# A change to a kernel

A Trainium2 kernel in raw Bass. Each change is traced through the code before it is run; then its result is given, and at the end why.

## The inputs

From the reference program:

~~~python
kernel_name = 'mk_gnn_preln_d4_gnn_r32_cd8cd6'
~~~

The reference program's inputs, by name, type and shape:

~~~text
x: float32 [3125, 128]
src: int32 [100000]
dst: int32 [100000]
edge_attr_16: float32 [100000, 16]
edge_attr_3: float32 [100000, 3]
L0_gnn_W_msg1: float32 [259, 128]
L0_gnn_b_msg1: float32 [128]
L0_gnn_W_msg2: float32 [128, 128]
L0_gnn_b_msg2: float32 [128]
L0_gnn_W_gate: float32 [256, 128]
L0_gnn_b_gate: float32 [128]
L0_gnn_W_upd1: float32 [256, 128]
L0_gnn_b_upd1: float32 [128]
L0_gnn_W_upd2: float32 [128, 128]
L0_gnn_b_upd2: float32 [128]
L0_gnn_ln_gamma: float32 [128]
L0_gnn_ln_beta: float32 [128]
L1_gnn_Ws: float32 [5, 128, 128]
L1_gnn_bs: float32 [5, 128]
L1_gnn_ews: float32 [5, 128, 16]
L1_gnn_ebs: float32 [5, 128]
L2_gnn_W1: float32 [128, 256]
L2_gnn_a1_src: float32 [256]
L2_gnn_a1_dst: float32 [256]
L2_gnn_b1: float32 [256]
L2_gnn_W2: float32 [256, 128]
L2_gnn_a2_src: float32 [128]
L2_gnn_a2_dst: float32 [128]
L2_gnn_b2: float32 [128]
L3_gnn_W: float32 [128, 128]
L3_gnn_att: float32 [4, 64]
~~~

## The kernel

This version passes the check below. Parts that the changes do not touch are left out, as marked.

~~~python
import concourse.bass as bass
from concourse import mybir
from contextlib import ExitStack
N, D, E = 3125, 128, 100000
P = 125
NT = N // P
EP = 128
ET = 4
CE = EP * ET
NC = 196
TILES = NC * ET
WD = 25
NW = N // WD
STEPS = NC + NW - 1
HP = NC // 2
FAR = 2048
KEYS = NT * WD
HOT = KEYS + 1
HALF_N = N // 2
AW = 1 + 16
# ... lines 21 to 24 left out
MW = AW + D
# ... lines 26 to 36 left out
RMAX = bass.bass_isa.ReduceOp.max
class Serial:
    def __init__(self, eng, sem, base=0):
        self.eng, self.sem, self.base, self.n = eng, sem, base, 0
    def __call__(self, ins):
        self.n += 1
        ins.then_inc(self.sem, 1)
        self.eng.wait_ge(self.sem, self.base + self.n)
# ... lines 45 to 48 left out
def prepare(nc, t, a, keep):
    with ExitStack() as ctx:
        sb = lambda n, s, d: ctx.enter_context(nc.sbuf_tensor("A_" + n, s, d))
        pb = lambda n, s, d: ctx.enter_context(nc.psum_tensor("A_" + n, s, d))
        sem = lambda n: ctx.enter_context(nc.semaphore("A_" + n))
        two = lambda n, s, d: [sb(f"{n}{u}", s, d) for u in range(2)]
# ... lines 55 to 62 left out
        hT = two("hT", [D, 4 * P], F32)
        w, b1 = sb("w", [D, 2 * D], F32), sb("b1", [P, D], F32)
        wc, wp = sb("wc", [3, D], F32), sb("wp", [3, 3, D], BF16)
        p_out, q_f = two("p_out", [P, 4, D], F32), sb("q_f", [P, 4, D], F32)
        q_part = [two(f"q_part{m}_", [P, 4, D], BF16) for m in range(3)]
# ... lines 68 to 73 left out
        step_id, left = sb("step_id", [EP, STEPS], F32), sb("left", [HP, 2, STEPS], F16)
# ... lines 75 to 79 left out
        (wloads, wc_in, feat_in, src_in, dst_in, last_in, iotas, chain, var_ready, std_ready, shift_ready, h_ready, hT_ps, hT_ready, pq_ps,
         p_ready, q_based, q_hi, q_rest, q_mid, q_ready, left_ready, cnt_ready, row_ready, row_stored, leave_ready, leave_stored,
         stored, tabled, zeroed, feat_hi, feat_rest, feat_mid, feat_lo, feat_stored, wp_ready, pad_stored) = (sem(n) for n in (
            "wloads", "wc_in", "feat_in", "src_in", "dst_in", "last_in", "iotas", "chain", "var_ready", "std_ready", "shift_ready",
            "h_ready", "hT_ps", "hT_ready", "pq_ps", "p_ready", "q_based", "q_hi", "q_rest", "q_mid", "q_ready", "left_ready", "cnt_ready",
            "row_ready", "row_stored", "leave_ready", "leave_stored", "stored", "tabled", "zeroed", "feat_hi", "feat_rest", "feat_mid",
            "feat_lo", "feat_stored", "wp_ready", "pad_stored"))
        x_in = [sem(f"x_in{u}") for u in range(B)]
        pq_stored = [sem(f"pq_stored{u}") for u in range(2)]
        h_stored = [sem(f"h_stored{u}") for u in range(B)]
# ... lines 90 to 94 left out
        def _(sp):
# ... lines 96 to 104 left out
            for g in range(G):
# ... lines 106 to 108 left out
                sp.wait_ge(p_ready, g + 1)
# ... lines 110 to 115 left out
            for m in range(3):
                sp.dma_start(t["Q"][m, N:N + 3 * WD, :], q_part[m][(G - 1) % 2][0:3 * WD, 0, :]).then_inc(pad_stored, 16)
# ... lines 118 to 125 left out
        def _(pool):
            i = nc.gpsimd.iota
            kw = dict(allow_small_or_imprecise_dtypes=True)
            i(edges_of[:, :], pattern=[[WD, NW - 1]], base=WD, channel_multiplier=0, **kw).then_inc(iotas, 1)
            i(step_id[:, :], pattern=[[1, STEPS]], base=0, channel_multiplier=0, **kw).then_inc(iotas, 1)
# ... lines 131 to 133 left out
            i(keep["iota_d"][:, :], pattern=[[1, WD]], base=0, channel_multiplier=0, **kw).then_inc(iotas, 1)
# ... lines 135 to 138 left out
        def _(act):
# ... lines 140 to 147 left out
            def feature(f):
# ... lines 149 to 151 left out
                nc.scalar.copy(feat_p[0][:], feat[:]).then_inc(feat_hi, 1)
                act.wait_ge(feat_rest, f + 1)
                nc.scalar.copy(feat_p[1][:], feat[:]).then_inc(feat_mid, 1)
# ... lines 155 to 165 left out
            def norm_tiles(g):
                i0, n = groups[g]
                act.wait_ge(shift_ready, g + 1)
                for q in range(n):
                    j = i0 + q
                    nc.scalar.activation(h[g % B][:, q, :], h[g % B][:, q, :], ACT.Relu, bias=dev[:, 1, j:j + 1], scale=dev[:, 0, j:j + 1]).then_inc(h_ready, 1)
            def p_tiles(g):
# ... lines 173 to 176 left out
                nc.scalar.copy(p_out[g % 2][:, 0:n, :], psP[g % 2][:, 0:n, :]).then_inc(p_ready, 1)
            def q_parts(g):
                n = groups[g][1]
                act.wait_ge(q_based, g + 1)
                nc.scalar.copy(q_part[0][g % 2][:, 0:n, :], q_f[:, 0:n, :]).then_inc(q_hi, 1)
                act.wait_ge(q_rest, g + 1)
                nc.scalar.copy(q_part[1][g % 2][:, 0:n, :], q_f[:, 0:n, :]).then_inc(q_mid, 1)
# ... lines 184 to 195 left out
            for g in range(G):
# ... lines 197 to 199 left out
                if g < 4:
                    for s in (2 * g, 2 * g + 1):
                        nc.scalar.copy(CT[:, 2 * s * N:2 * (s + 1) * N].bitcast(F32), zero_from).then_inc(zeroed, 1)
# ... lines 203 to 215 left out
            nc.scalar.copy(room[:, 0:N], zero_from).then_inc(zeroed, 1)
            nc.scalar.copy(room[:, N:(3 * N + 1) // 2], zero_from[:, 0:(N + 1) // 2]).then_inc(zeroed, 1)
            act.wait_ge(zeroed, 10)
        @block.tensor
        def _(pe):
            pe.wait_ge(left_ready, 1)
            for q in range(2):
                last = nc.tensor.matmul(psC[:, 0:STEPS], ones[:], left[:, q, :], start=q == 0, stop=q == 1)
            last.then_inc(cnt_ready, 1)
            def turn(g):
                i0, n = groups[g]
                if g >= 2:
                    pe.wait_ge(hT_ready, g - 1)
                for q in range(n):
                    pe.wait_ge(h_ready, i0 + q + 1)
                    last = nc.tensor.transpose(psT[g % 2][:, q * P:(q + 1) * P], h[g % B][:, q, :], keep["ident32"][0:P, 0:P])
# ... lines 232 to 234 left out
            for g, (i0, n) in enumerate(groups):
                if g + 1 < G:
                    turn(g + 1)
                pe.wait_ge(hT_ready, g + 1)
                if g >= 2:
                    pe.wait_ge(p_ready, g - 1)
# ... lines 241 to 247 left out
        def _(dve):
# ... lines 249 to 261 left out
            def spread(g):
# ... lines 263 to 266 left out
                v.scalar_tensor_tensor(out=dev[:, 1, c], in0=mv[:, c, 0], scalar=-1.0, in1=dev[:, 0, c], op0=ALU.mult, op1=ALU.mult).then_inc(shift_ready, 1)
            def turned(g):
# ... lines 269 to 272 left out
                v.tensor_copy(hT[g % 2][:, 0:w_], psT[g % 2][:, 0:w_]).then_inc(hT_ready, 1)
# ... lines 274 to 286 left out
            def windows(of, scale, shift):
                link(v.tensor_scalar(win[:], of, scale, shift, ALU.mult, ALU.add))
                link(v.tensor_scalar(win[:], win[:], ROUND, None, ALU.add))
                link(v.tensor_scalar(win[:], win[:], -ROUND, None, ALU.add))
            four = lambda x: x.rearrange("p (c t) -> p c t", t=ET)
            key, place = keep["ab"][:, :, 0:ET], keep["ab"][:, :, ET:2 * ET]
            def identities():
                dve.wait_ge(iotas, 5)
                link(v.tensor_copy(keep["ident32"][:], keep["iota_lo"]))
                link(v.tensor_scalar(keep["ident32"][:], keep["ident32"][:], keep["rowid"][:], None, ALU.is_equal))
                link(v.tensor_copy(keep["ident16"][:], keep["ident32"][:]))
# ... lines 298 to 311 left out
            def weight_parts():
# ... lines 313 to 317 left out
                for n in range(2):
                    last = v.tensor_scalar(third[:, n:n + 1], keep["rowid"][:], float(WD * (n + 1)), float(-WD), ALU.is_ge, ALU.mult)
                link(last)
                link(v.tensor_tensor(keep["rowmod"][:], keep["rowid"][:], third[:, 0:1], ALU.add))
                link(v.tensor_tensor(keep["rowmod"][:], keep["rowmod"][:], third[:, 1:2], ALU.add))
            def step_tables():
                dve.wait_ge(cnt_ready, 1)
                link(v.tensor_tensor(keep["far"][:], step_id[:], psC[:, 0:STEPS], ALU.subtract))
                link(v.tensor_copy(keep["chunk_of"], psC[96:97, 0:STEPS]))
                link(v.memset(keep["same"][0:WD, :], 0.0))
                link(v.tensor_tensor(keep["same"][0:WD, 1:STEPS], keep["far"][0:WD, 1:STEPS], keep["far"][0:WD, 0:STEPS - 1], ALU.is_equal))
                link(v.tensor_scalar(keep["base"][0:3 * WD, :], keep["far"][0:3 * WD, :], float(WD), float(-HALF_N), ALU.mult, ALU.add))
                link(v.tensor_scalar(keep["far"][:], keep["far"][:], float(FAR), None, ALU.mult))
            def feature(f):
                dve.wait_ge(feat_hi, f + 1)
                v.tensor_tensor(feat[:], feat[:], feat_p[0][:], ALU.subtract).then_inc(feat_rest, 1)
                dve.wait_ge(feat_mid, f + 1)
                v.tensor_tensor(feat_p[2][:], feat[:], feat_p[1][:], ALU.subtract).then_inc(feat_lo, 1)
            def edge_tables():
                dve.wait_ge(dst_in, 32)
                dve.wait_ge(src_in, 16)
                windows(dst[:], 1.0 / WD, -12.0 / WD)
                link(v.scalar_tensor_tensor(out=place, in0=four(win[:]), scalar=float(FAR - WD), in1=four(dst[:]), op0=ALU.mult, op1=ALU.add))
                dve.wait_ge(row_stored, 32)
                windows(keep["src"][:], 1.0 / P, -62.0 / P)
                link(v.scalar_tensor_tensor(out=keep["lo"][:], in0=win[:], scalar=float(-P), in1=keep["src"][:], op0=ALU.mult, op1=ALU.add))
                v.scalar_tensor_tensor(out=key, in0=four(win[:]), scalar=float(WD), in1=place, op0=ALU.mult, op1=ALU.add).then_inc(tabled, 1)
            for g in range(2):
                statistics(g)
                spread(g)
            identities()
            leaves()
            dve.wait_ge(wloads, 32)
            turned(0)
            for g in range(G):
                if g + 2 < G:
                    statistics(g + 2)
                    spread(g + 2)
                if g + 1 < G:
                    turned(g + 1)
                q_first(g)
                q_second(g)
                if g == 0:
                    weight_parts()
                    step_tables()
                if 1 <= g <= 3:
                    feature(g - 1)
                if g == 4:
                    edge_tables()
def edge_loop(nc, t, a, keep):
    with ExitStack() as ctx:
        sb = lambda n, s, d: ctx.enter_context(nc.sbuf_tensor("B_" + n, s, d))
        pb = lambda n, s, d: ctx.enter_context(nc.psum_tensor("B_" + n, s, d))
        sem = lambda n: ctx.enter_context(nc.semaphore("B_" + n))
# ... lines 372 to 377 stand in the diff
        rel = two("rel", [EP, 2 * ET], F32)
        hot_m, hot_lo = two("hot_m", [EP, ET, HOT], F16), two("hot_lo", [EP, ET, EP], F16)
        hot_d = [sb(f"hot_d{u}", [EP, ET, WD], F32) for u in range(V)]
        place, qw = two("place", [KQ, V * CE], F16), two("qw", [K, V, D], BF16)
        hT = [sb(f"hT{u}", [K, CE], BF16) for u in range(V)]
# ... lines 383 to 389 stand in the diff
        four_in = [sem(f"four_in{u}") for u in range(2)]
# ... lines 391 to 398 stand in the diff
        def window(k, c):
            if isinstance(k, int) and k == 0:
                return 0
            return nc.s_assert_within(k - c, 0, NW - 1, skip_runtime_bounds_check_because="each step before this one left a chunk or a window, so the step less its chunk is its window")
        def ahead(c, c0):
            return nc.s_assert_within(c - c0, 0, V - 1, skip_runtime_bounds_check_because="a step leaves at most one chunk, and the fourth step has three before it")
        def steps(eng, body):
            for u in range(U):
                body(u, u, 0)
            with eng.Fori(1, STEPS // U - 1) as i:
                for u in range(U):
                    body(i * U + u, u, i)
            for u in range(U):
                body(STEPS - U + u, u, STEPS // U - 1)
        def chunk(eng, k):
            return eng.value_load(keep["chunk_of"][0:1, bass.ds(k, 1)], min_val=0, max_val=NC - 1)
        @block.sync
        def _(sp):
            for u in range(2):
                for s in range(V):
                    sp.dma_start(qw[u][KQ:K, s, :], t["wq"]).then_inc(fixed, 16)
            def body(k, u, i):
                f, b = u % V, u // V
                c = chunk(sp, k)
                if f == 0:
                    sp.wait_ge(q_ps, k + V)
                    sp.wait_ge(attr_used, k + V)
                    sp.dma_start(place[b][:], row_v[:, bass.ds(c * CE, V * CE)].broadcast_to([KQ, V * CE])).then_inc(four_in[b], 16)
                    w0 = window(k, c)
                    for m in range(3):
                        q_rows = t["Q"][m, bass.ds(w0 * WD, V * WD), :].rearrange("(w r) n -> r w n", r=WD)
                        sp.dma_start(qw[b][m * WD:(m + 1) * WD, :, :], q_rows).then_inc(four_in[b], 16)
                    sp.dma_start(attr[b][:], a["attr16"][:, bass.ds(c, V), :, :]).then_inc(four_in[b], 16)
                sp.wait_ge(q_ps, k + 5)
                sp.dma_start(hT[f][KQ:K, :], feat_v[:, bass.ds(c * CE, CE)]).then_inc(feat_in[f], 16)
            steps(sp, body)
        @block.gpsimd
        def _(pool):
            for c in range(NC):
                if c >= RING:
                    gone = pool.value_load(keep["leave"][0:1, c - RING:c - RING + 1], min_val=0, max_val=STEPS - 1)
                    pool.wait_ge(pre_ready, gone + 3)
                    pool.sem_inc(go, 1)
                for q in range(ET):
                    nc.gpsimd.indirect_dma_start(
                        out=pg[:, c % RING, q, :], out_offset=None, in_=t["P"],
                        in_offset=bass.IndirectOffsetOnAxis(ap=keep["src"][:, c * ET + q:c * ET + q + 1], axis=0),
                    ).then_inc(landed[c % 2], 16)
                if c:
                    pool.wait_ge(landed[(c - 1) % 2], 16 * ET * ((c - 1) // 2 + 1))
                    pool.sem_inc(p_ready, 1)
            pool.wait_ge(landed[(NC - 1) % 2], 16 * ET * ((NC - 1) // 2 + 1))
            pool.sem_inc(p_ready, 1)
        @block.vector
        def _(dve):
# ... lines 454 to 462 stand in the diff
            chunks = {}
            def prepare_step(k, u, i):
                b, f, j = u % 2, u % V, u // V
                c = chunks[u] = chunk(dve, k)
                v.tensor_scalar(rel[b][:], keep["ab"][:, bass.ds(c, 1), :].squeeze(1), keep["far"][:, bass.ds(k, 1)], None, ALU.subtract).then_inc(rel_ready, 1)
                if f == 0:
                    chunks["first"] = c
                    dve.wait_ge(four_in[j], i * 80 + 80)
                at = 0 if f == 0 else ahead(c, chunks["first"])
                dve.wait_ge(feat_in[f], i * 32 + j * 16 + 16)
                v.tensor_scalar(hT[f][0:KQ, :], place[j][:, bass.ds(at * CE, CE)], keep["base"][0:KQ, bass.ds(k, 1)], keep["rowmod"][0:KQ, :], ALU.subtract, ALU.is_equal).then_inc(hT_ready, 1)
                v.tensor_copy(msg[f][:, :, 1:AW], attr[j][:, bass.ds(at, 1), :, :].squeeze(1)).then_inc(attr_used, 1)
                v.tensor_tensor(hot_lo[b][:], keep["iota_lo"].unsqueeze(1).broadcast_to([EP, ET, EP]),
                                keep["lo"][:, bass.ds(c * ET, ET)].unsqueeze(2).broadcast_to([EP, ET, EP]), ALU.is_equal)
                dve.wait_ge(rel_ready, k + 1)
                for q in range(ET):
                    last = v.tensor_scalar(hot_m[b][:, q, :], keep["iota_key"][:], rel[b][:, q:q + 1], None, ALU.is_equal)
                dve.wait_ge(g_ps, k + 1)
                v.tensor_tensor(hot_d[f][:], keep["iota_d"][:].unsqueeze(1).broadcast_to([EP, ET, WD]),
                                rel[b][:, ET:2 * ET].unsqueeze(2).broadcast_to([EP, ET, WD]), ALU.is_equal).then_inc(hot_ready, 1)
            def add(k, u, i):
                b, f = u % 2, u % V
                c = chunks[u]
# ... lines 486 to 503 stand in the diff
            act.wait_ge(primed, 1)
            chunks = {}
# ... lines 506 to 516 stand in the diff
            def body(k, u, i):
                b, f = u % 2, u % V
                c = chunks[u] = chunk(act, k)
# ... lines 520 to 535 stand in the diff
        def _(pe):
            pe.sem_inc(q_ps, 2 * V)
            pe.sem_inc(c_ps, 4)
            pe.sem_inc(g_ps, 4)
            pe.wait_ge(fixed, 32 * V)
            pe.wait_ge(primed, 1)
            chunks = {}
            def query(k, u):
                b, f, j = u % 2, u % V, u // V
                c = chunks[u] = chunk(pe, k)
                if f == 0:
                    chunks["first"] = c
                at = 0 if f == 0 else ahead(f + chunks["first"], c)
                pe.wait_ge(hT_ready, k + 1)
                pe.wait_ge(pre_ready, k + 1)
                for q in range(ET):
                    last = nc.tensor.matmul(psE[b][:, q, :], hT[f][:, q * EP:(q + 1) * EP], qw[j][:, bass.ds(at, 1), :].squeeze(1), start=True, stop=True)
                last.then_inc(q_ps, 1)
            def counts(k, u):
                b = u % 2
                pe.wait_ge(hot_ready, k + 1)
                for s in range(2):
                    s0, n = s * HALF[0], HALF[s]
                    pe.wait_ge(c_out, k * 2 + s + 1)
                    for q in range(ET):
                        nc.tensor.matmul(psC[b][s][:, 0:n * WD], hot_lo[b][:, q, :], hot_m[b][:, q, s0 * WD:(s0 + n) * WD], start=q == 0, stop=False)
            def carry(k, u):
                b = u % 2
                w = window(k, chunks[u])
                for s in range(2):
                    s0, n = s * HALF[0], HALF[s]
                    pe.wait_ge(c_out, k * 2 + s + 3)
                    nc.tensor.matmul(psC[b][s][:, 0:n * WD], keep["ident16"][:], CT[:, s0:s0 + n, bass.ds(w * WD, WD)], start=False, stop=True).then_inc(c_ps, 1)
# ... lines 569 to 578 stand in the diff
                    chunks[0] = chunks["first"] = chunk(pe, k)
                counts(k, u)
                if not (isinstance(k, int) and k == STEPS - 1):
                    query(k + 1, (u + 1) % U)
                if not (isinstance(k, int) and k == 0):
                    sum_up(k - 1, (u + U - 1) % U)
                carry(k, u)
            steps(pe, body)
            sum_up(STEPS - 1, U - 1)
def node_update(nc, t, a, keep):
    with ExitStack() as ctx:
        sb = lambda n, s, d: ctx.enter_context(nc.sbuf_tensor("C_" + n, s, d))
        pb = lambda n, s, d: ctx.enter_context(nc.psum_tensor("C_" + n, s, d))
        sem = lambda n: ctx.enter_context(nc.semaphore("C_" + n))
        two = lambda n, s, d: [sb(f"{n}{u}", s, d) for u in range(2)]
        GC = 4 * P
        groups = [(g, min(4, NT - g)) for g in range(0, NT, 4)]
        G = len(groups)
        CT = keep["CT"]
        ha, ext, deg = keep["ha"], keep["ext"], keep["deg"]
        wh, ws = sb("wh", [D, 2, D], F32), sb("ws", [D, 2, D], F32)
        bm2, wd, wu2 = sb("bm2", [D, 1], F32), sb("wd", [1, 2, D], F32), sb("wu2", [D, D], F32)
        bg, bu1, bu2 = sb("bg", [D, 1], F32), sb("bu1", [D, 1], F32), sb("bu2", [D, 1], F32)
        gamma, beta = sb("gamma", [P, D], F32), sb("beta", [P, D], F32)
        h = two("h", [P, 4, D], F32)
        x_all = sb("x", [P, NT, D], F32)
        x = [x_all[:, i0:i0 + n, :] for i0, n in groups]
        hT, gate, new = two("hT", [D, GC], F32), two("gate", [D, GC], F32), two("new", [D, GC], F32)
        s, sT, degT = two("s", [P, 4, MW], F32), sb("sT", [D, GC], F32), two("degT", [1, GC], F32)
        up = sb("up", [D, GC], F32)
        wm2, wa, wm2T = new[1][:, 0:D], new[1][:, D:3 * D].rearrange("p (k n) -> p k n", n=D), up[:, 0:D]
        part, cols = sb("part", [P, 4, AW], BF16), sb("cols", [P, 4, 2 * E0], F32)
        stats, mv, dev = sb("stats", [P, 2, 4, 6], F32), sb("mv", [P, 2, 4, 2], F32), sb("dev", [P, 2, 4, NT], F32)
        psH, psS, psU, psG, psV = (pb(n, [D, 512], F32) for n in ("psH", "psS", "psU", "psG", "psV"))
        psX = pb("psX", [EB, 512], F32)
        psO = [pb(f"psO{u}", [P, 4, D], F32) for u in range(2)]
        (loads, wT_ps, wT_out, w_ps, w_out, turned, hT_out, u_ps, g_ps, up_out, gate_out, v_ps, new_ready, back_ps, shift1, normed1,
         x_based, x_ready, shift2, h_ready, chain, diag, sT_out, eT_out, x_in, x_stored, var1, std1, var2, std2, biases, cols_ready, pchain) = (sem(n) for n in (
            "loads", "wT_ps", "wT_out", "w_ps", "w_out", "turned", "hT_out", "u_ps", "g_ps", "up_out", "gate_out", "v_ps", "new_ready",
            "back_ps", "shift1", "normed1", "x_based", "x_ready", "shift2", "h_ready", "chain", "diag", "sT_out", "eT_out", "x_in", "x_stored", "var1", "std1", "var2", "std2", "biases", "cols_ready", "pchain"))
        s_in = [sem(f"s_in{u}") for u in range(2)]
        h_in = [sem(f"h_in{u}") for u in range(2)]
        block = ctx.enter_context(nc.Block())
        def tiles(ap, g):
            i0, n = groups[g]
            return rows(ap)[:, i0:i0 + n, :]
        @block.sync
        def _(sp):
            def load(g):
                if g >= 2:
                    sp.wait_ge(turned, g - 1)
                sp.dma_start(h[g % 2][:, 0:groups[g][1], :], tiles(t["h"], g)).then_inc(h_in[g % 2], 16)
                sp.dma_start(s[g % 2][:, 0:groups[g][1], :], tiles(t["S"][0:N, :], g)).then_inc(s_in[g % 2], 16)
# ... lines 632 to 646 left out
        def _(pool):
# ... lines 648 to 655 left out
            def edge_parts(g):
# ... lines 657 to 660 left out
                sums, hi = s[g % 2][:, 0:n, 0:AW], part[:, 0:n, :]
                out = lambda b, m: cols[:, 0:n, b + 1 + m * AW:b + 1 + (m + 1) * AW]
                for b in (0, E0):
                    last = p.tensor_copy(cols[:, 0:n, b:b + 1], sums[:, :, 0:1])
                link(last)
                link(p.tensor_scalar(deg[:, i0:i0 + n], s[g % 2][:, 0:n, 0], 1.0, None, ALU.add))
                link(p.tensor_copy(sums[:, :, 0:1], deg[:, i0:i0 + n].unsqueeze(2)))
                for m in range(3):
                    link(p.tensor_copy(hi, sums))
                    if m < 2:
                        p.tensor_tensor(sums, sums, hi, ALU.subtract)
# ... lines 672 to 687 left out
        def _(pe):
            pe.wait_ge(loads, 16 * 7)
            nc.tensor.transpose(psV[:, 0:D], wm2, keep["ident32"][:]).then_inc(wT_ps, 1)
            pe.wait_ge(wT_out, 1)
            nc.tensor.matmul(psU[:, 0:2 * D], wm2T, new[1][:, D:3 * D], start=True, stop=True)
            nc.tensor.matmul(psG[0:1, 0:2 * D], bm2[:], new[1][:, D:3 * D], start=True, stop=True).then_inc(w_ps, 1)
            def turn(g):
# ... lines 695 to 703 left out
                for q in range(groups[g][1]):
                    c = slice(q * P, (q + 1) * P)
                    nc.tensor.transpose(psH[:, c], h[g % 2][:, q, :], keep["ident32"][0:P, 0:P])
                    nc.tensor.transpose(psS[:, c], s[g % 2][:, q, AW:MW], keep["ident32"][0:P, 0:P])
                    last = nc.tensor.transpose(psX[:, c], cols[:, q, 0:EB], keep["ident32"][0:P, 0:P])
                last.then_inc(turned, 1)
            def products(g):
# ... lines 711 to 714 left out
                for ps, k, out, done in ((psU, 1, up_out, u_ps), (psG, 0, gate_out, g_ps)):
# ... lines 716 to 719 left out
                    nc.tensor.matmul(ps[:, 0:w], wd[:, k, :], degT[g % 2][:, 0:w], start=False, stop=True).then_inc(done, 1)
# ... lines 721 to 726 left out
            def back(g):
# ... lines 728 to 732 left out
                for q in range(groups[g][1]):
                    last = nc.tensor.transpose(psO[g % 2][:, q, :], new[g % 2][:, q * P:(q + 1) * P], keep["ident32"][:])
# ... lines 735 to 744 left out
        def _(act):
# ... lines 746 to 750 left out
            def take(g):
# ... lines 752 to 755 left out
                if g >= 2:
                    act.wait_ge(g_ps, g - 1)
                    act.wait_ge(new_ready, g - 1)
                nc.scalar.copy(hT[g % 2][:, 0:w], psH[:, 0:w]).then_inc(hT_out, 1)
                nc.scalar.copy(degT[g % 2][:, 0:w], psX[0:1, 0:w])
                i0 = groups[g][0]
                b, c0 = (0, i0 * P) if i0 < EARLY_T else (E0, (i0 - EARLY_T) * P)
                nc.scalar.copy(ext[b:b + EP3, c0:c0 + w], psX[b:b + EP3, 0:w]).then_inc(eT_out, 1)
            def root(g, k, ready, done):
                if 0 <= g < G:
                    i0, n = groups[g]
                    act.wait_ge(ready, g + 1)
                    nc.scalar.activation(dev[:, k, 1, i0:i0 + n], dev[:, k, 0, i0:i0 + n], ACT.Sqrt).then_inc(done, 1)
            def norm_first(g):
# ... lines 770 to 773 left out
                for q in range(n):
                    last = nc.scalar.activation(ha[:, i0 + q, 1:D + 1], psO[g % 2][:, q, :], ACT.Identity, bias=dev[:, 0, 2, i0 + q:i0 + q + 1], scale=dev[:, 0, 3, i0 + q:i0 + q + 1])
                last.then_inc(normed1, 1)
            def norm_second(g):
# ... lines 778 to 781 left out
                for q in range(n):
                    last = nc.scalar.activation(ha[:, i0 + q, 1:D + 1], x[g][:, q, :], ACT.Relu, bias=dev[:, 1, 2, i0 + q:i0 + q + 1], scale=dev[:, 1, 3, i0 + q:i0 + q + 1])
# ... lines 784 to 786 left out
            for g in range(G + 2):
                take(g + 1)
                if g < G:
# ... lines 790 to 794 left out
                    act.wait_ge(g_ps, g + 1)
                    if g >= 2:
                        act.wait_ge(new_ready, g - 1)
                    nc.scalar.activation(gate[g % 2][:, 0:w], psG[:, 0:w], ACT.Sigmoid, bias=bg[:]).then_inc(gate_out, 1)
# ... lines 799 to 804 left out
        def _(dve):
# ... lines 806 to 811 left out
            v.tensor_copy(wd[:], psG[0:1, 0:2 * D].rearrange("p (k n) -> p k n", n=D)).then_inc(w_out, 1)
# ... lines 813 to 821 left out
            def spread(g, k, done, ready):
                if 0 <= g < G:
                    i0, n = groups[g]
                    c = slice(i0, i0 + n)
                    dve.wait_ge(done, g + 1)
                    link(v.reciprocal(dev[:, k, 3, c], dev[:, k, 1, c]))
                    v.scalar_tensor_tensor(out=dev[:, k, 2, c], in0=mv[:, k, 0:n, 0], scalar=-1.0, in1=dev[:, k, 3, c], op0=ALU.mult, op1=ALU.mult).then_inc(ready, 1)
# ... lines 829 to 832 left out
            def second(g):
# ... lines 834 to 838 left out
                link(v.tensor_tensor(og, og, gamma[:].unsqueeze(1).broadcast_to([P, n, D]), ALU.mult))
# ... lines 840 to 843 left out
            def take(g):
                if g < G:
                    w = groups[g][1] * P
                    dve.wait_ge(turned, g + 1)
                    if g:
                        dve.wait_ge(g_ps, g)
# ... lines 850 to 852 left out
            for g in range(G + 2):
                take(g + 1)
                if g < G:
# ... lines 856 to 862 left out
                    link(v.tensor_tensor(new[g % 2][:, c], new[g % 2][:, c], gate[g % 2][:, c], ALU.mult))
# ... lines 864 to 868 left out
def sage(nc, t, a, keep):
    with ExitStack() as ctx:
        sb = lambda n, s, d: ctx.enter_context(nc.sbuf_tensor("D_" + n, s, d))
        pb = lambda n, s, d: ctx.enter_context(nc.psum_tensor("D_" + n, s, d))
        sem = lambda n: ctx.enter_context(nc.semaphore("D_" + n))
        L, NB, XB = 5, 3, 3
# ... lines 875 to 877 left out
        GF = len(first)
        U = GF + L * NT
# ... lines 880 to 895 left out
        psT, psG = [pb(f"psT{u}", [D, 512], F32) for u in range(2)], [pb(f"psG{u}", [P, 512], F32) for u in range(2)]
        psC = pb("psC", [D, 512], F32)
        (loads, w_in, ew_ps, ewT_out, ewW_ps, ewW_out, va_ps, va_out, z_ready, sums, turned, hT_ready, g_ps, p0, rest_ready, p1,
         parts_ready, x_ready, var_ready, sd_ready, norm_ready, h_ready, consts, chain) = (sem(n) for n in (
            "loads", "w_in", "ew_ps", "ewT_out", "ewW_ps", "ewW_out", "va_ps", "va_out", "z_ready", "sums", "turned", "hT_ready", "g_ps",
            "p0", "rest_ready", "p1", "parts_ready", "x_ready", "var_ready", "sd_ready", "norm_ready", "h_ready", "consts", "chain"))
        square_ready, bound_ps, bound_sq, bound_root, col_out = (sem(n) for n in ("square_ready", "bound_ps", "bound_sq", "bound_root", "col_out"))
        x_in, x_stored = [sem(f"x_in{u}") for u in range(XB)], [sem(f"x_stored{u}") for u in range(XB)]
# ... lines 904 to 922 left out
        def _(pe):
            def turn_first(q):
# ... lines 925 to 927 left out
                if q >= 2:
                    pe.wait_ge(hT_ready, q - 1)
                for c in range(n):
                    last = nc.tensor.transpose(psT[q % 2][:, c * P:(c + 1) * P], ha[:, i0 + c, 1:D + 1], keep["ident32"][:])
                last.then_inc(turned, 1)
            def product_first(q):
                i0, n = first[q]
                pe.wait_ge(hT_ready, q + 1)
                if q >= 2:
                    pe.wait_ge(rest_ready, q - 1)
                for c in range(n):
                    last = nc.tensor.matmul(psG[q % 2][:, c * D:(c + 1) * D], hT4[q % 2][:, c * P:(c + 1) * P], W[:, 0, :], start=True, stop=True)
                last.then_inc(g_ps, 1)
            def turn(n):
# ... lines 942 to 948 left out
                pe.wait_ge(hT_ready, q - 1)
                nc.tensor.transpose(psT[q % 2][:, 0:P], of, keep["ident32"][:]).then_inc(turned, 1)
            def product(n):
                l, j, q = n // NT, n % NT, n - NT + GF
                pe.wait_ge(hT_ready, q + 1)
# ... lines 954 to 957 left out
                if n >= M:
                    nc.tensor.matmul(psG[q % 2][:, 0:2], hT[:, q % 2, :], va[:], start=True, stop=True).then_inc(g_ps, 1)
                else:
                    nc.tensor.matmul(psG[q % 2][:, 0:D], hT[:, q % 2, :], W[:, l, :], start=True, stop=True).then_inc(g_ps, 1)
            turn_first(0)
            pe.wait_ge(w_in, 16)
            for q in range(GF):
                turn_first(q + 1)
                product_first(q)
                if q == 1:
                    pe.wait_ge(loads, 16 * 6)
                    for l in range(L):
                        last = nc.tensor.transpose(psB[0][:, l * 32:l * 32 + AW], ew[:, l, :], keep["ident32"][0:AW, 0:AW])
# ... lines 971 to 986 left out
            for m in range(M):
# ... lines 988 to 1006 left out
                last.then_inc(sums, 1)
# ... lines 1008 to 1011 left out
        def _(act):
# ... lines 1013 to 1018 left out
            def split_first(q):
                i0, n = first[q]
                act.wait_ge(turned, q + 1)
                if q >= 2:
                    act.wait_ge(g_ps, q - 1)
                nc.scalar.activation(hT4[q % 2][:, 0:n * P], psT[q % 2][:, 0:n * P], ACT.Relu).then_inc(hT_ready, 1)
                act.wait_ge(g_ps, q + 1)
                three = lambda ap: ap[:, 0:n * D].rearrange("p (j n) -> p j n", n=D)
                nc.scalar.copy(parts[0][:, i0:i0 + n, 0:D], three(psG[q % 2])).then_inc(p0, 1)
                act.wait_ge(rest_ready, q + 1)
                nc.scalar.copy(parts[0][:, i0:i0 + n, D:2 * D], three(rest4[q % 2])).then_inc(p1, 1)
            def turned_out(n):
                q = n - NT + GF
                act.wait_ge(turned, q + 1)
                act.wait_ge(g_ps, q - 1)
                nc.scalar.activation(hT[:, q % 2, :], psT[q % 2][:, 0:P], ACT.Relu).then_inc(hT_ready, 1)
            def split(n):
                l, j, q = n // NT, n % NT, n - NT + GF
                turned_out(n)
                act.wait_ge(g_ps, q + 1)
                to = parts[l % 2]
                nc.scalar.activation(to[:, j, 0:D], psG[q % 2][:, 0:D], ACT.Identity, scale=rdeg[:, j:j + 1]).then_inc(p0, 1)
                act.wait_ge(rest_ready, q + 1)
                nc.scalar.copy(to[:, j, D:2 * D], rest[:, q % 2, :]).then_inc(p1, 1)
# ... lines 1043 to 1048 left out
            for j in range(NT):
# ... lines 1050 to 1052 left out
                nc.scalar.activation(ha[:, j, 1:D + 1], x[:, j % XB, :], ACT.Relu, bias=dev[:, 3, j:j + 1], scale=dev[:, 2, j:j + 1]).then_inc(h_ready, 1)
# ... lines 1054 to 1057 left out
        def _(dve):
# ... lines 1059 to 1066 left out
            def turned_weights():
# ... lines 1068 to 1078 left out
                v.tensor_scalar(square, square, va[:, 0:1], va[:, 0:1], ALU.mult, ALU.mult).then_inc(square_ready, 1)
# ... lines 1080 to 1089 left out
            def split_first(q):
# ... lines 1091 to 1094 left out
                v.tensor_tensor(three(rest4[q % 2]), three(psG[q % 2]), part(0), ALU.subtract).then_inc(rest_ready, 1)
                dve.wait_ge(p1, q + 1)
                v.tensor_tensor(part(2), three(rest4[q % 2]), part(1), ALU.subtract).then_inc(parts_ready, 1)
            def split(n):
# ... lines 1099 to 1101 left out
                v.scalar_tensor_tensor(out=r, in0=psG[q % 2][:, 0:D], scalar=rdeg[:, j:j + 1], in1=to[:, j, 0:D], op0=ALU.mult, op1=ALU.subtract).then_inc(rest_ready, 1)
# ... lines 1103 to 1113 left out
            def maxima(j):
                dve.wait_ge(g_ps, U - NT + j + 1)
                if j == 0:
                    link(v.memset(acc, 0.0))
                v.tensor_copy(ha[:, j, D + 1:D + 3], psG[(U - NT + j) % 2][:, 0:2]).then_inc(col_out, 1)
                dve.wait_ge(col_out, j + 1)
                link(v.tensor_scalar(pos[:, j % 2:j % 2 + 1], ha[:, j, D + 1:D + 2], bound[:, 3:4], 0.5, ALU.mult, ALU.add))
# ... lines 1121 to 1123 left out
            link(v.tensor_scalar(bound[:, 3:4], bound[:, 2:3], 0.25, None, ALU.mult))
            for m in range(M):
                dve.wait_ge(sums, m + 1)
# ... lines 1127 to 1136 left out
                v.scalar_tensor_tensor(out=xj, in0=z[:, m % NB, :], scalar=rdeg[:, j:j + 1], in1=xj, op0=ALU.mult, op1=ALU.add).then_inc(x_ready, 1)
# ... lines 1138 to 1143 left out
                v.scalar_tensor_tensor(out=dev[:, 3, j:j + 1], in0=mv[:, 0:1], scalar=-1.0, in1=dev[:, 2, j:j + 1], op0=ALU.mult, op1=ALU.mult).then_inc(norm_ready, 1)
# ... lines 1145 to 1148 left out
def attend(nc, t, a, keep, name, second):
    with ExitStack() as ctx:
        sb = lambda n, s, d: ctx.enter_context(nc.sbuf_tensor(f"{name}_{n}", s, d))
        pb = lambda n, s, d: ctx.enter_context(nc.psum_tensor(f"{name}_{n}", s, d))
        sem = lambda n: ctx.enter_context(nc.semaphore(f"{name}_{n}"))
# ... lines 1154 to 1177 left out
        (chain, amax, amax_all, masked, turned, mx_out, zeroed, b_ready, b_ps, bT_ready, rows_stored, x_ready, e_ready, w_ready, w_used,
         x_stored, rz_ready, loads, v_ps, v_ready, o_ready, o_turned, oT_out, r_ps, r_out, z_ps, z_out, x_in, x_based, x_new, var_ready,
         sd_ready, norm_ready, cleared) = (sem(n) for n in (
# ... lines 1181 to 1183 left out
        row_in, stored = [sem(f"row_in{u}") for u in range(2)], [sem(f"stored{u}") for u in range(2)]
# ... lines 1185 to 1199 left out
        def due(g, k, step):
            at = g - NT - k
            c, at = at // NT, at % NT
            return c * CB + at // step if at >= 0 and 0 <= c < NCH and at % step == 0 and at // step < CB else None
# ... lines 1204 to 1262 left out
        def _(dve):
# ... lines 1264 to 1268 left out
            link(v.tensor_scalar(as8, a_s, 0.8, None, ALU.mult))
            link(v.tensor_scalar(as2, a_s, 0.2, None, ALU.mult))
            if second:
# ... lines 1272 to 1276 left out
                link(v.tensor_scalar(big, a_s, one[:, 2:3], 0.25, ALU.mult, ALU.mult))
                link(v.tensor_scalar(pos, big, 0.5, None, ALU.add))
                base = link.n
                with dve.Fori(0, NT) as s:
                    step = Serial(dve, chain, base + s)
                    step(v.scalar_tensor_tensor(out=acc, in0=CT[:, bass.ds(s * N, N)], scalar=pos[:, bass.ds(s, 1)],
                                                in1=acc, op0=ALU.min, op1=ALU.max))
                link.n += NT
            dve.sem_inc(masked, 1)
# ... lines 1286 to 1298 left out
            link(v.tensor_scalar(mx, mx, -0.5, 4.0, ALU.add, ALU.mult))
            link(v.scalar_tensor_tensor(out=mx, in0=mx, scalar=largest, in1=a_d, op0=ALU.mult, op1=ALU.add))
            link(v.scalar_tensor_tensor(out=m, in0=mx, scalar=0.2, in1=mx, op0=ALU.mult, op1=ALU.max))
            v.tensor_tensor(b12[:, 0:NT], a_d, m, ALU.subtract)
            v.scalar_tensor_tensor(out=b12[:, NT:2 * NT], in0=a_d, scalar=0.2, in1=m, op0=ALU.mult, op1=ALU.subtract).then_inc(b_ready, 1)
# ... lines 1304 to 1314 left out
            def weight(g):
# ... lines 1316 to 1319 left out
                v.scalar_tensor_tensor(out=w[g % SLOTS], in0=w[g % SLOTS], scalar=2.0, in1=CT[:, s * N + c * CW:s * N + (c + 1) * CW], op0=ALU.min, op1=ALU.mult).then_inc(w_ready, 1)
# ... lines 1321 to 1327 left out
            def renew(n):
                c, j = n // CB, n % CB
                k, at = place(j)
# ... lines 1331 to 1333 left out
                v.scalar_tensor_tensor(out=x[:, n, :], in0=psO[c % 2][k][:, at + 1:at + DA], scalar=rz[:, c % 2, j:j + 1], in1=x[:, n, :], op0=ALU.mult, op1=ALU.add).then_inc(x_new, 1)
# ... lines 1335 to 1339 left out
            def scales(n):
                c = n // CB
                if n % CB == 0:
# ... lines 1343 to 1346 left out
                    v.scalar_tensor_tensor(out=dev[:, 3, :], in0=mv[:, :, 0], scalar=-1.0, in1=dev[:, 2, :], op0=ALU.mult, op1=ALU.mult).then_inc(norm_ready, 1)
# ... lines 1348 to 1365 left out
        def _(act):
# ... lines 1367 to 1371 left out
            def divide(n):
                c, j = n // CB, n % CB
                k, at = place(j)
# ... lines 1375 to 1378 left out
                nc.scalar.activation(o[:, n % 2, :], psO[c % 2][k][:, at + 1:at + DA], ACT.Copy, scale=rz[:, c % 2, j:j + 1]).then_inc(o_ready, 1)
# ... lines 1380 to 1383 left out
            def normal(n):
# ... lines 1385 to 1389 left out
                nc.scalar.activation(o[:, n % 2, :], x[:, n, :], ACT.Relu, bias=dev[:, 3, j:j + 1], scale=dev[:, 2, j:j + 1]).then_inc(o_ready, 1)
            def turned_out(n):
# ... lines 1392 to 1394 left out
                nc.scalar.copy(oT[:, n % 2, :], psT[n % TB][:, 0:P]).then_inc(oT_out, 1)
# ... lines 1396 to 1402 left out
            def rows_out(n):
                act.wait_ge(z_ps, n + 1)
                z = psZ[n % ZB][0:P, 0:WZ]
                if second:
# ... lines 1407 to 1410 left out
                    nc.scalar.copy(tab[:, c % 2, j, :], z).then_inc(z_out, 1)
                else:
                    nc.scalar.copy(keep["ha2"][:, n, 1:1 + WZ], z).then_inc(z_out, 1)
# ... lines 1414 to 1426 left out
        def _(pe):
# ... lines 1428 to 1435 left out
            for g in range(0, NT, 4):
# ... lines 1437 to 1440 left out
                for q in range(n):
                    last = nc.tensor.transpose(psX[b][0:P, q * P:(q + 1) * P], acc[:, (g + q) * P:(g + q + 1) * P], keep["ident32"][:])
                last.then_inc(turned, 1)
            pe.wait_ge(b_ready, 1)
            nc.tensor.transpose(psT[0][0:2 * NT, 0:P], b12[:], keep["ident32"][:]).then_inc(b_ps, 1)
# ... lines 1446 to 1448 left out
            def sums(g):
# ... lines 1450 to 1458 left out
                for j in range(CB):
                    k, at = place(j)
                    last = nc.tensor.matmul(psO[c % 2][k][:, at:at + DA], w[g % SLOTS][:, j * P:(j + 1) * P], ha[:, s, 0:DA], start=False, stop=s == NT - 1 and j in (2, 4))
                last.then_inc(w_used, 1)
            def turn(n):
# ... lines 1464 to 1466 left out
                nc.tensor.transpose(psT[n % TB][:, 0:P], o[:, n % 2, :], keep["ident32"][:]).then_inc(o_turned, 1)
# ... lines 1468 to 1486 left out
            for g in range(ENDS):
                sums(g)
# ... lines 1489 to 1495 left out
def top_attention(nc, t, a, keep, out):
    with ExitStack() as ctx:
        sb = lambda n, s, d: ctx.enter_context(nc.sbuf_tensor("F3_" + n, s, d))
        pb = lambda n, s, d: ctx.enter_context(nc.psum_tensor("F3_" + n, s, d))
        sem = lambda n: ctx.enter_context(nc.semaphore("F3_" + n))
# ... lines 1501 to 1529 left out
        (chain, turned, aj_out, aj_stored, row_in, signs, d_ready, key_ps, key_out, picked, idx_ready, mixed, z_ready, e_ready, o_ready, o_stored) = (
            sem(n) for n in ("chain", "turned", "aj_out", "aj_stored", "row_in", "signs", "d_ready", "key_ps", "key_out", "picked", "idx_ready",
                             "mixed", "z_ready", "e_ready", "o_ready", "o_stored"))
        ct_ready, low_ready, el_ready, closed = (sem(n) for n in ("ct_ready", "low_ready", "el_ready", "closed"))
        x_in = [sem(f"x_in{u}") for u in range(2)]
        gathered = [sem(f"gathered{u}") for u in range(2)]
# ... lines 1536 to 1566 left out
        def _(pool):
            for T in range(TILES_ALL):
# ... lines 1569 to 1572 left out
                for i in range(TOP):
                    nc.gpsimd.indirect_dma_start(
                        out=got[G % 2][:, (T % GT) * TOP + i, :], out_offset=None, in_=t["tab"],
                        in_offset=bass.IndirectOffsetOnAxis(ap=index[:, u * TOP + i:u * TOP + i + 1], axis=0),
                    ).then_inc(gathered[G % 2], 16)
        @block.tensor
        def _(pe):
            nc.tensor.transpose(psA[:], keep["aj"].rearrange("p g j -> p (g j)"), keep["ident32"]).then_inc(turned, 1)
# ... lines 1581 to 1592 left out
        def _(act):
            act.wait_ge(turned, 1)
            nc.scalar.copy(ajT[:], psA[:]).then_inc(aj_out, 1)
            def sign(h, j):
                at = h * NT + j
                if j == 0:
                    act.wait_ge(row_in, 16 * (h + 1))
                for k, c, n in ((0, 0, JW), (1, JW, N - JW)):
                    if at + k:
                        act.wait_ge(signs, 2 * at + k)
                    nc.scalar.activation(junk[:, 0:n], row[0:P, c:c + n], ACT.Sign, bias=keep["aj"][:, h, j:j + 1], scale=-1.0,
                                         accum_out=rho[:, k, at:at + 1]).then_inc(signs, 1)
            for j in range(NT):
                sign(0, j)
            for T in range(TILES_ALL):
# ... lines 1608 to 1610 left out
                for q, (c, w) in enumerate(cols):
                    act.wait_ge(key_ps, Q * T + q + 1)
                    nc.scalar.copy(key[T % 2][:, c:c + w], psK[:, q, 0:w]).then_inc(key_out, 1)
# ... lines 1614 to 1623 left out
        def _(dve):
# ... lines 1625 to 1631 left out
            def make_ready(s):
                for c0 in range(0, N, SW):
                    n = min(SW, N - c0)
                    c = CT[:, s * N + c0:s * N + c0 + n]
                    v.tensor_scalar(scratch[:, 0:n], c, 0.0, ABSENT, ALU.is_equal, ALU.mult)
# ... lines 1637 to 1642 left out
            def ranks(g):
                dve.wait_ge(signs, 2 * NT * (g + 1))
                link(v.tensor_tensor(rank[:], rho[:, 0, g * NT:(g + 1) * NT], rho[:, 1, g * NT:(g + 1) * NT], ALU.add))
                link(v.tensor_scalar(rank[:], rank[:], 0.5, None, ALU.mult))
# ... lines 1647 to 1650 left out
                for j in range(NT):
                    last = v.tensor_scalar(drow[:, j * P:(j + 1) * P], keep["ident16"], rank[:, j:j + 1], None, ALU.mult)
                last.then_inc(d_ready, 1)
            def weigh(G):
# ... lines 1655 to 1662 left out
                link(v.tensor_tensor(cnt[:], cnt[:], r[:], ALU.mult))
# ... lines 1664 to 1668 left out
                link(v.tensor_scalar(r[:], r[:], -1.0, float(TOP), ALU.mult, ALU.add))
# ... lines 1670 to 1672 left out
                link(v.scalar_tensor_tensor(out=r[:], in0=z[:], scalar=0.2, in1=z[:], op0=ALU.mult, op1=ALU.max))
                link(v.tensor_tensor(three(e[:]), three(r[:]), three(r[:])[:, :, 0:1].broadcast_to([P, GT, TOP]), ALU.subtract))
                v.tensor_scalar(e[:], e[:], 0.0, None, ALU.min).then_inc(z_ready, 1)
            def mix(G):
# ... lines 1677 to 1687 left out
                dve.sem_inc(mixed, 1)
# ... lines 1689 to 1725 left out
def program(nc, a, out):
# ... lines 1727 to 1733 left out
    with ExitStack() as ctx:
        sb = lambda n, s, d: ctx.enter_context(nc.sbuf_tensor(n, s, d))
        keep = {
            "ident32": sb("ident32", [EP, EP], F32), "ident16": sb("ident16", [EP, EP], F16),
            "CT_all": sb("counts_T", [EP, NT * N + 1], F16),
            "landed": [ctx.enter_context(nc.semaphore(f"landed{u}")) for u in range(2)],
# ... lines 1740 to 1811 left out
~~~

## The check

Each version is built for the chip and then run in the instruction-level simulator with its race detector on. The run must end, and the outputs must be finite and agree with the reference within bounds. A version can fail by a data race, a semaphore race, a deadlock, NaN or inf, wrong values, a read of memory that it has not written, or a refusal by the build. The simulator fills memory that was never written with NaN and refuses most reads of bytes that still belong to an earlier tile. The race detector takes semaphore waits and drains, with what follows from them, as order. Queue order serves between TensorE's matmuls and transposes, except in the row-tile case below; on another engine it does not order a compute instruction's write after an earlier compute instruction's read, whatever the distance. It also counts as data races, when nothing orders them, two engines on one PSUM bank and 32-partition quadrant, reads included; two matmuls from different row tiles of one tiling mode into one bank and quadrant; and two Pool instructions in which different Q7 cores both read or both write the same 16 partitions, the cores being counted from each operand's start partition. A wait on an engine's compute instruction covers its earlier compute instructions. Most reads of SBUF or PSUM bytes last written under another tensor's name are refused, padding included.

## Change 1, to the kernel above

~~~diff
--- before.py
+++ after.py
@@ -372,6 +372,7 @@
         two = lambda n, s, d: [sb(f"{n}{u}", s, d) for u in range(2)]
         V = 4
         U = 2 * V
+        LAG = 3
         KQ = 3 * WD
         K = KQ + 27
         CT = keep["CT_all"][:, 0:NT * N].rearrange("p (s d) -> p s d", d=N)
@@ -383,7 +384,7 @@
         attr = two("attr", [EP, V, ET, 16], F32)
         pg = sb("pg", [EP, RING, ET, D], F32)
         msg = [sb(f"msg{u}", [EP, ET, MW], F32) for u in range(V)]
-        prev, sums = two("prev", [WD, MW], F32), two("sums", [WD, V, MW], F32)
+        run, sums = two("run", [WD, MW], F32), two("sums", [WD, V, MW], F32)
         psE = [pb(f"psE{u}", [EP, ET, D], F32) for u in range(2)]
         psC = [[pb(f"psC{u}{b}", [EP, 512], F32) for b in range(2)] for u in range(2)]
         psG = [pb(f"psG{u}", [WD, 512], F32) for u in range(2)]
@@ -391,8 +392,8 @@
         feat_in = [sem(f"feat_in{u}") for u in range(V)]
         sums_stored = [sem(f"sums_stored{u}") for u in range(2)]
         landed = keep["landed"]
-        (fixed, primed, rel_ready, hT_ready, hot_ready, q_ps, c_ps, g_ps, pre_ready, relu_done, c_out, g_out, p_ready, attr_used, go) = (sem(n) for n in (
-            "fixed", "primed", "rel_ready", "hT_ready", "hot_ready", "q_ps", "c_ps", "g_ps", "pre_ready", "relu_done", "c_out", "g_out", "p_ready", "attr_used", "go"))
+        (fixed, primed, rel_ready, hT_ready, hot_ready, q_ps, c_ps, g_ps, pre_ready, relu_done, c_out, g_out, p_ready, attr_used, go, run_ready) = (sem(n) for n in (
+            "fixed", "primed", "rel_ready", "hT_ready", "hot_ready", "q_ps", "c_ps", "g_ps", "pre_ready", "relu_done", "c_out", "g_out", "p_ready", "attr_used", "go", "run_ready"))
         row_v = t["row"].rearrange("(o e) -> o e", o=1)
         feat_v = t["feat"].rearrange("r m f e -> (r m f) e")
         block = ctx.enter_context(nc.Block())
@@ -454,9 +455,10 @@
             v = nc.vector
             dve.sem_inc(pre_ready, 2)
             dve.sem_inc(attr_used, 2 * V)
+            dve.sem_inc(run_ready, 2)
             for u in range(2):
-                v.memset(prev[u][:], 0.0)
                 v.memset(sums[u][:], 0.0)
+            v.memset(run[1][:], 0.0)
             for u in range(V):
                 last = v.memset(msg[u][:, :, 0:1], 1.0)
             last.then_inc(primed, 1)
@@ -486,18 +488,28 @@
                 dve.wait_ge(p_ready, c + 1)
                 dve.wait_ge(q_ps, k + 2 * V + 1)
                 v.tensor_tensor(msg[f][:, :, 17:MW], psE[b][:], pg[:, bass.ds(c % RING, 1), :, :].squeeze(1), ALU.add).then_inc(pre_ready, 1)
+            def add_sums(k, u):
+                b = u % 2
+                dve.wait_ge(g_ps, k + 5)
+                dve.wait_ge(g_out, k + 1)
+                dve.wait_ge(run_ready, k + 2)
+                v.scalar_tensor_tensor(out=run[b][:], in0=run[1 - b][:], scalar=keep["same"][0:WD, bass.ds(k, 1)], in1=psG[b][:, 0:MW], op0=ALU.mult, op1=ALU.add).then_inc(run_ready, 1)
             prepare_step(0, 0, 0)
             def body(k, u, i):
                 last = isinstance(k, int) and k == STEPS - 1
+                if not (isinstance(k, int) and k < LAG):
+                    add_sums(k - LAG, (u - LAG) % U)
                 if u == 0 and not (isinstance(k, int) and k == 0):
                     chunks[0] = chunks["first"] = chunk(dve, k)
                 add(k, u, i)
                 if not last:
                     prepare_step(k + 1, (u + 1) % U, i + (u + 1) // U)
             steps(dve, body)
+            for k in range(STEPS - LAG, STEPS):
+                add_sums(k, k % U)
         @block.scalar
         def _(act):
-            act.sem_inc(g_out, 1)
+            act.sem_inc(g_out, 2)
             act.sem_inc(c_out, 4)
             for u in range(2):
                 act.sem_inc(sums_stored[u], 16)
@@ -506,11 +518,10 @@
             def take_sums(k, u, i, c, c0):
                 b, f, j = u % 2, u % V, u // V
                 at = 0 if f == 0 else ahead(f + c0, c)
-                act.wait_ge(g_ps, k + 5)
-                nc.scalar.activation(prev[b][:], psG[b][:, 0:MW], ACT.Copy, scale=keep["same"][0:WD, bass.ds(k + 1, 1)])
-                nc.scalar.copy(sums[j][:, bass.ds(at, 1), :].squeeze(1), psG[b][:, 0:MW]).then_inc(g_out, 1)
+                act.wait_ge(run_ready, k + 3)
+                nc.scalar.copy(sums[j][:, bass.ds(at, 1), :].squeeze(1), run[b][:]).then_inc(g_out, 1)
                 if f == V - 1:
-                    act.wait_ge(g_out, k + 2)
+                    act.wait_ge(g_out, k + 3)
                     act.wait_ge(sums_stored[1 - j], i * 16 + 16 + 16 * j)
                     out_rows = t["S"][bass.ds(window(k - f, c0) * WD, V * WD), :].rearrange("(w r) n -> r w n", r=WD)
                     act.dma_start(out_rows, sums[j][:]).then_inc(sums_stored[j], 16)
@@ -520,16 +531,18 @@
                 w = window(k, c)
                 act.wait_ge(pre_ready, k + 3)
                 nc.scalar.activation(msg[f][:, :, 17:MW], msg[f][:, :, 17:MW], ACT.Relu).then_inc(relu_done, 1)
-                if u:
-                    take_sums(k - 1, u - 1, i, chunks[u - 1], chunks[(u - 1) // V * V])
-                elif not (isinstance(k, int) and k == 0):
-                    take_sums(k - 1, U - 1, i - 1, chunk(act, k - 1), chunk(act, k - V))
+                if u >= LAG:
+                    take_sums(k - LAG, u - LAG, i, chunks[u - LAG], chunks[(u - LAG) // V * V])
+                elif not (isinstance(k, int) and k < LAG):
+                    done = u - LAG + U
+                    take_sums(k - LAG, done, i - 1, chunk(act, k - LAG), chunk(act, k - LAG - done % V))
                 for s in range(2):
                     act.wait_ge(c_ps, k * 2 + s + 5)
                     s0, n = s * HALF[0], HALF[s]
                     nc.scalar.copy(CT[:, s0:s0 + n, bass.ds(w * WD, WD)], psC[b][s][:, 0:n * WD].rearrange("p (s d) -> p s d", d=WD)).then_inc(c_out, 1)
             steps(act, body)
-            take_sums(STEPS - 1, U - 1, STEPS // U - 1, chunks[U - 1], chunks[V])
+            for u in range(U - LAG, U):
+                take_sums(STEPS - U + u, u, STEPS // U - 1, chunks[u], chunks[V])
             for u in range(2):
                 act.wait_ge(sums_stored[u], 16 * (STEPS // U) + 16)
         @block.tensor
@@ -569,10 +582,10 @@
             def sum_up(k, u):
                 b, f = u % 2, u % V
                 pe.wait_ge(relu_done, k + 1)
-                pe.wait_ge(g_out, k + 1)
+                pe.wait_ge(run_ready, k + 1)
                 for q in range(ET):
-                    nc.tensor.matmul(psG[b][:, 0:MW], hot_d[f][:, q, :], msg[f][:, q, :], start=q == 0, stop=False)
-                nc.tensor.matmul(psG[b][:, 0:MW], keep["ident32"][0:WD, 0:WD], prev[1 - b][:], start=False, stop=True).then_inc(g_ps, 1)
+                    last = nc.tensor.matmul(psG[b][:, 0:MW], hot_d[f][:, q, :], msg[f][:, q, :], start=q == 0, stop=q == ET - 1)
+                last.then_inc(g_ps, 1)
             query(0, 0)
             def body(k, u, i):
                 if u == 0 and not (isinstance(k, int) and k == 0):
~~~

### Trace

1. Hunks in order.
 - `LAG = 3` added.
 - `prev` is renamed `run`, still two [25, MW] F32 tiles.
 - Semaphore `run_ready` is added.
 - Vector preamble: `run_ready` is raised by 2. The `prev` memsets go, and `run[1]` alone is zeroed.
 - Vector gets `add_sums` (reads `psG[b]`, `run[1-b]`, `keep["same"]`; writes `run[b]`), called at the head of `body` for k-3 and three times after the loop.
 - Scalar: the `g_out` base goes from 1 to 2. `take_sums` copies `run[b]` into `sums`, is called for k-3, and has a three-trip tail.
 - Tensor: `sum_up` waits on `run_ready` in place of `g_out`, and the identity matmul of `prev` goes.

2. Arithmetic. The old form is psG(k) = products + prev(k-1), with prev(k-1) = psG(k-1) * same[k]. The new form is run(k) = run(k-1) * same[k] + psG(k). `same[:,0]` is 0 by the memset in `step_tables`, and columns 1 to 390 hold equality with the step before. STEPS = 196+125-1 = 320, so columns run to 319. The old tail read `same` at k+1 up to 320 only if called at 319, which would be out of range; that read now goes. At k=0, run[1] is zero and same[0] is 0, so run(0) = psG(0). The 390 above is wrong: the columns are 0 to 319. The recurrence agrees.

3. Operands of the new vector instruction. It has one PSUM tensor (`psG[b]`) and one SBUF tensor (`run[1-b]`), with a [25,1] pointer scalar from `same`, all starting at partition 0. The Trainium skill's PSUM page allows one PSUM tensor input on VectorE, and this has one. The output is F32 SBUF. `same` is a `keep` tensor whose dtype is not printed; its scalar use on ScalarE existed before, and VectorE reads a pointer at its own dtype. The quadrants agree, so the two-SBUF-input hang form does not apply.

4. Run U = 8, STEPS = 320, 40 blocks. `steps` calls body with ints for k 0..7, then a loop for i 1..38, then ints 312..319. In the loop, k is an expression, so `k < LAG` is not tested and `add_sums(k-3, (u-3)%8)` runs; k ≥ 8 there. Parity: (u-3)%8 has the parity of k-3, since 8 is even. The tail runs k=317,318,319 with k%8 = 5,6,7. Every k appears once.

5. PE semaphores. `g_ps` starts at 4, and sum_up(k) raises it to k+5. add_sums(k) waits for `g_ps` ≥ k+5: exactly sum_up(k) done. `run_ready` starts at 2, and add_sums(k) makes it k+3. add_sums(k) waits for k+2, which is add_sums(k-1) complete; for k=0 that is 2, the base. sum_up(k) waits for k+1, which is add_sums(k-2) done, the last reader of psG[b]. psG has two one-bank tiles, so PE writing bank b while vector reads 1-b is a different bank. Group start is q==0 and stop is q==3, one group per bank.

6. Does the zeroing of run[1] precede add_sums(0)? The memset of `run[1]` has no increment. The following `last.then_inc(primed, 1)` covers it only for a waiter on `primed`. Does vector itself wait? add_sums(0) runs at k=3 on vector and waits `g_ps` ≥ 5. PE waited for `primed` ≥ 1 before any matmul, and a wait on an engine's compute instruction covers its earlier compute instructions. So memset -> primed -> PE -> g_ps -> vector is ordered.

7. run[b] write-after-read: add_sums(k) overwrites run(k-2), read by take_sums(k-2) on scalar and by add_sums(k-1). The latter is closed by `run_ready` ≥ k+2. For the former, `g_out` starts at 2, and take_sums(k) makes it k+3; so take_sums(k-2) gives k+1, which add_sums(k) awaits. For k=0 and 1 the waits are 1 and 2, met by the base. The scalar wait `run_ready` ≥ k+3 is add_sums(k). The store waits `g_out` ≥ k+3, the copy itself.

8. `hot_d[f]` and `msg[f]` reuse, V=4. prepare_step(k+1) in body k writes hot_d[(k+1)%4], last read by sum_up(k-3). Its wait is `dve.wait_ge(g_ps, k'+1)` with k'=k+1, so k+2, which is sum_up(k-3). The wait stands. But `msg[f][:, :, 1:AW]` is written earlier in prepare_step, before that wait. For k'=k+1, what proves sum_up(k'-4)=sum_up(k-3) done? Now add_sums(k-3) at the head of body k waits for g_ps k+2: sum_up(k-3). Ordered, and more strongly than earlier. For k<3, msg slots are fresh, with step 3's k'=4 handled at body 3 by add_sums(0).

9. Deadlock by hand. Vector body k needs sum_up(k-3) and take_sums(k-5). PE body k does counts(k) (hot_ready k+1, from prepare_step(k) in vector body k-1), query(k+1) (hT_ready k+2, from vector body k; pre_ready k+2, which counts from 2, thus add(k-1)), then sum_up(k-1) needing `relu_done` k and run_ready k, i.e. add_sums(k-3), vector body k's head. carry(k) follows and waits c_out 2k+s+3, base 4, so evacuation of step k-1. Scalar body k: relu(k) needs pre_ready k+3, add(k) in vector body k; take_sums(k-3) needs add_sums(k-3), same vector body; then c_ps. Vector body k: sum_up(k-3) is in PE body k-2, which needs add_sums(k-5) in vector body k-2 and relu(k-3). Its prior query(k-1) needs prepare_step(k-1), vector body k-2. All are earlier. add(k)'s `q_ps` k+9 with base 8 is query(k), PE body k-1, which needs vector body k-1; sum_up(k-2), issued behind it, is not involved. take_sums(k-5) sits in scalar body k-2, after relu(k-2), vector body k-2. No cycle is found.
 Tail: add_sums(317) needs sum_up(317) in PE body 318; add_sums(319) needs the final sum_up(319), which needs run_ready 320 = add_sums(317), and take_sums(317), in scalar's tail after body 319. No cycle.

10. Scalar indices. At u=3: take_sums(k-3, 0, i, chunks[0], chunks[0]). At u=7: done 4, chunks[4]. At u=0: done=5, `chunk(act,k-3)`, first = k-3-1 = k-4, which for k=8 is 4, correct. u=1: done 6, k-3-2 = k-5 = 4; u=2: done 7, k-3-3 = 4. Tail: u=5..7 gives 317..319, with chunks[4] as first. `ahead(f+c0, c)` is f+c0-c, unchanged.
 At u<3 in loop blocks, does `chunks[u]` get overwritten before its use? It is read only from u≥3 with the current block's values, so not stale.
 Register pressure: before, chunks 0, 4 and u-1 were kept; now chunks 0, 4 and those of the last three. The tail needs chunks[5..7] in addition. A small growth.

11. Store reuse. For j=0 at f=3, k=3: wait `sums_stored[1]` ≥ i*16+16; base 16 each. The i passed is that of the step's block: u=2 yields done=7 with i-1, j=1. j=1 waits sums_stored[0] ≥ 32+16(i-1+...) consistently: i'*16+32 is the j=0 store of block i'. So the next block's writes to sums[0] follow that. In Python ints, i=0 at k<3 is skipped, so i-1 is never negative. The final wait 16*40+16 matches 40 stores per tile plus the base.
 Are the `sums` memsets ordered before scalar's copies? `act.wait_ge(primed,1)` covers them.

12. Remaining: step 9's `pre_ready` and relu edges on msg. add(k) writes msg[f][17:], after body head's g_ps k+2, sum_up(k-3), later than sum_up(k-4). `run_ready` is incremented by vector alone, and its initial sem_inc precedes; `g_out` by scalar alone. The PSUM bank use by scalar's old psG reads is gone.
 Accuracy: run adds in F32 on vector instead of in PSUM, the identity product replaced by an exact multiply by 0 or 1.

13. Forecast. The riskiest access is add_sums(k) overwriting run[b] while scalar may still copy run(k-2), closed by `dve.wait_ge(g_out, k + 1)`; the next is PE rewriting psG[b], closed by `pe.wait_ge(run_ready, k + 1)`. No printed line leaves a gap, so the version should pass, with the build's register allocation as the residual doubt.

Verdict before the run: it passes the check (chance of passing: 85 in 100).

### Result

The version failed with a data race.

~~~text
RaceCondition: Single-core race (core 0)
WRITE(B_sums0) without proper synchronization with prior op WRITE(B_sums0) which is Activation instruction #124, but this WRITE is only synchronized with Activation instructions through #122.
Prior Instruction I-8362 : ACT TensorCopy wait:S[B_run_ready]>=3 out=[dt.float32@B_sums0_set:[[580, 25], [1, 145]]] in=[dt.float32@B_run0_set:[[145, 25], [1, 145]]]  update:S[B_g_out]++1
Current Instruction I-8395 : ACT TensorCopy out=[dt.float32@B_sums0_set:R[Activation_tmp_8404][[580, 25], [1, 145]]] in=[dt.float32@B_run1_set:[[145, 25], [1, 145]]]  update:S[B_g_out]++1
~~~

## Trying a fix

The prior write is `take_sums(0)`, which waits for `run_ready` 3 and fills `sums[0]` from `run[0]`; the current one is `take_sums(1)`, from `run[1]` at a register-held offset, so the two writes may overlap. Scalar queue order does not close that. Before the change `take_sums(k)` waited for `sum_up(k)`, which waited for `g_out` k+1 over a base of 1: copy k-1. Now it waits for `add_sums(k)`, whose `g_out` k+1 over a base of 2 counts only through copy k-2; for k=1 that is the base alone. Losing the wait for copy k-1 in `sum_up` set it off. Copy k needs copy k-1 complete, `g_out` k+2. Waiting on Scalar leaves Vector's shorter dependence alone.

~~~diff
--- before.py
+++ after.py
@@ -520,4 +520,5 @@
                 at = 0 if f == 0 else ahead(f + c0, c)
                 act.wait_ge(run_ready, k + 3)
+                act.wait_ge(g_out, k + 2)
                 nc.scalar.copy(sums[j][:, bass.ds(at, 1), :].squeeze(1), run[b][:]).then_inc(g_out, 1)
                 if f == V - 1:
~~~

The base of 2 plus copies 0 to k-1 makes exactly k+2, so each write to `sums` follows the one before, for every k and in the tail. The awaited copy always stands earlier in Scalar's own stream, so no cycle arises. The chain also orders the increments of `g_out` behind those that Vector counts. What remains is a second race hidden by this one; the recounted `run`, `psG`, `msg` and store edges show none. Chance of passing: 89 in 100.

The patched version passed the check.

The run confirms that with `act.wait_ge(g_out, k + 2)` no race is left for the check to find; the patched version was not run on a chip. The wait cures the fault, since it names exactly copy k-1. It orders every `sums` copy after the previous one, also where the two fill different slots, as the kernel before the change did. By the same count, `dve.wait_ge(g_out, k + 2)` in `add_sums` would close the edge too, by making Vector wait for copy k-1; that variant was not run.

## Why change 1 failed

The overlap is real, not only a doubt about a register-held offset. `at = ahead(f + c0, c)` is 1 + 0 − c for step 1, so it is slot 0 again when step 0 left a chunk and the window stayed. Later steps of a window overwrite the earlier running total, so the order of the copies matters.

The deciding rule is the check's: outside TensorE, queue order between two compute instructions does not stand in for a wait. Before the change the order came through PE, by `pe.wait_ge(g_out, k + 1)` in `sum_up` and then `act.wait_ge(g_ps, k + 5)`.

Whether a chip would be harmed is unclear. The Trainium skill's ScalarE page says that back-to-back ACTIVATEs overlap by about 93 ns, and three other scalar instructions stand between the two copies that the message names.

The trace in hindsight. No step visited the write-after-write on `sums[j]`. Step 7 tested `g_out` only for the reuse of `run[b]` and for the store, and found that `add_sums(k)` awaits `take_sums(k-2)`. That same count shows the previous copy, k-1, left open. Step 11 looked at `sums` only against the stores and the memsets, and did not ask whether two of the four copies into a tile can share a slot; step 10 even wrote `f+c0-c` and called it unchanged.

Step 1 also left out the replaced scalar wait, and no step listed what `act.wait_ge(g_ps, k + 5)` had carried through PE's removed `pe.wait_ge(g_out, k + 1)`.

Step 2's remark that the old read of `same` at 320 would be out of range was unsupported: the tile's width is not printed and the old kernel passed. Step 8's "more strongly than earlier" was unsupported as well: `add(k)` already waited for `query(k)` by `dve.wait_ge(q_ps, k + 2 * V + 1)`, and PE issues `query(k)` after `sum_up(k-3)`.

Step 13's "No printed line leaves a gap" was wrong.

To carry over. When a change removes or replaces a wait on another engine's semaphore, recount which earlier instruction of the waiting engine itself the old chain had proved complete. Outside TensorE, check that count for every two accesses of that engine that may touch the same bytes, at least one of them a write; copies whose dynamic index can name the same slot twice are one such case.
